# Graph network layers: gather sums, routed experts, edge tensor products

A Trainium2 kernel in raw Bass, and a series of changes to it. Each change is traced through the code, then its result is given.

Nodes are held as 50 tiles of 125 rows, and edges are visited in 440 windows of 256, each tied to one node tile by `net.win_tab`. For each window, indirect gathers on `pool` fetch source rows, the vector engine builds one-hot destination matrices, the tensor engine sums the messages in PSUM, and the vector engine adds the sum to the tile's accumulator. The experts stage ranks tokens per expert, scatters them to a DRAM buffer, runs 162 tiles of a two-matrix Gelu network with weights loaded per tile, and gathers the results back to be weighted. Each phase gives each engine that it uses its own instruction stream, in most cases walked by `for_tiles` or `Fori` over small rings of buffers. Counted semaphores order the streams: a consumer waits for the producer's total, and a producer waits for the count that frees its slot.

## The inputs

The reference program's inputs, by name, type and shape:

~~~text
x: float32 [6250, 256]
src: int32 [100000]
dst: int32 [100000]
edge_attr_4: float32 [100000, 4]
edge_attr_8: float32 [100000, 8]
node_vec1: float32 [6250, 1]
L0_gnn_W_gc: float32 [256, 256]
L0_gnn_b_gc: float32 [256]
L0_gnn_W_res: float32 [256, 256]
L0_gnn_b_res: float32 [256]
L0_gnn_Wg: float32 [256, 64]
L0_gnn_bg: float32 [64]
L0_gnn_w1: float32 [64, 256, 512]
L0_gnn_b1: float32 [64, 512]
L0_gnn_w2: float32 [64, 512, 256]
L0_gnn_b2: float32 [64, 256]
L0_gnn_gamma: float32 [256]
L0_gnn_beta: float32 [256]
L1_gnn_w_neigh: float32 [256, 256]
L1_gnn_w_self: float32 [256, 256]
L1_gnn_b_self: float32 [256]
L2_gnn_W_conv: float32 [256, 128]
L2_gnn_b_conv: float32 [128]
L2_gnn_W_lin: float32 [128, 256]
L2_gnn_b_lin: float32 [256]
L3_gnn_sc_w0: float32 [64, 64]
L3_gnn_sc_w1: float32 [64, 64]
L3_gnn_lin1_w0: float32 [64, 64]
L3_gnn_lin1_w1: float32 [64, 64]
L3_gnn_fc_w1: float32 [8, 64]
L3_gnn_fc_w2: float32 [64, 256]
L3_gnn_lin2_w00: float32 [64, 64]
L3_gnn_lin2_w01: float32 [64, 64]
L3_gnn_lin2_w10: float32 [64, 64]
L3_gnn_lin2_w11: float32 [64, 64]
~~~

## The kernel

This version passes the check below. Parts that the changes do not touch are left out, as marked.

~~~python
from contextlib import ExitStack
import numpy as np
import concourse.bass as bass
from concourse import mybir
F32 = mybir.dt.float32
I32 = mybir.dt.int32
U32 = mybir.dt.uint32
BF16 = mybir.dt.bfloat16
ALU = mybir.AluOpType
ACT = mybir.ActivationFunctionType
AX_X = mybir.AxisListType.X
ds = bass.ds
N = 6250
E = 100000
D = 256
P = 125
T = N // P
Q = 128
WIN = 2 * Q
WPI = 8
WINDOWS = -(-((E + T * (WIN - 1)) // WIN) // WPI) * WPI
EC = E // P
X_EXP = 64
HID = 512
CAP = 1024
MT = -(-((2 * N + X_EXP * (Q - 1)) // Q) // 6) * 6
TOK_ROWS = MT * Q
MUL = 64
LN_EPS = 1e-5
BN_EPS = 1e-5
assert N == P * T and E == P * EC and T % 2 == 0
class Chain:
    def __init__(self, eng, sem, base=0):
        self.eng, self.sem, self.base, self.n = eng, sem, base, 0
    def __call__(self, ins):
        self.n += 1
        ins.then_inc(self.sem, 1)
        self.eng.wait_ge(self.sem, self.base + self.n)
def for_tiles(eng, count, body, ahead=(), ring=2):
    def step(t, b, first, last_b):
        for lead, f in ahead:
# ... lines 42 to 55 left out
    for b in range(ring):
        step(count - ring + b, b, False, b)
def carry_wait(eng, sem):
    eng.sem_inc(sem, 1)
def bc(ap, axis, shape):
    return ap.unsqueeze(axis).broadcast_to(shape)
class Net:
    def __init__(self, nc, ctx, a):
        self.nc, self.a = nc, a
        def sb(name, shape, dt=F32):
            return ctx.enter_context(nc.sbuf_tensor(name, shape, dt))
# ... lines 67 to 87 left out
        self.bank = [ctx.enter_context(nc.psum_tensor(f"bank{i}", [Q, 512], F32)) for i in range(8)]
# ... lines 89 to 93 left out
class Phase:
# ... lines 95 to 105 left out
    def sb(self, name, shape, dt=F32):
        return self.ctx.enter_context(self.nc.sbuf_tensor(f"{self.name}_{name}", shape, dt))
    def sem(self, name):
        sem = self.nc.alloc_semaphore(f"{self.name}_{name}")
        self.net.used.append(sem)
        return sem
# ... lines 112 to 132 left out
def prepare(net):
    nc, a = net.nc, net.a
    COLS = 8
    with net.phase("prep") as ph:
# ... lines 137 to 159 left out
        with ph.block() as block:
            @block.gpsimd
            def _(pool):
                pool.memset(net.ones[:, :], 1.0).then_inc(s_const, 1)
                pool.memset(net.eps[:, :], LN_EPS).then_inc(s_const, 1)
                pool.iota(net.iota_i[:, :], [[1, WINDOWS]], base=0, channel_multiplier=0,
                          allow_small_or_imprecise_dtypes=True).then_inc(s_const, 1)
                pool.iota(net.part_i[:, :], [[0, 2]], base=0, channel_multiplier=1,
                          allow_small_or_imprecise_dtypes=True).then_inc(s_const, 1)
                pool.wait_ge(s_const, 4)
                pool.affine_select(out=net.ident[:, :], in_=net.ones[:, :], compare_op=ALU.is_equal, fill=0.0,
                                   base=0, pattern=[[-1, Q]], channel_multiplier=1).then_inc(s_const, 1)
                pool.affine_select(out=net.tri[:, :], in_=net.ones[:, :], compare_op=ALU.is_ge, fill=0.0,
                                   base=-1, pattern=[[1, Q]], channel_multiplier=-1).then_inc(s_const, 1)
            def load_windows(eng, first, count, sem):
                eng.wait_ge(s_tab, 2)
                with eng.Fori(first, first + count) as w:
                    e0 = eng.value_load(net.win_tab[0:1, ds(WINDOWS + w, 1)], min_val=0, max_val=E)
                    eng.dma_start(edges_w[:, ds(4 * w, 4)],
                                  edge_rows[ds(e0, WIN), :].rearrange("(p j) w -> p (j w)", j=2)).then_inc(sem, 16)
            @block.sync
            def _(sp):
                for k, name in enumerate(("src", "dst")):
                    sp.dma_start(ids[k], a[name].rearrange("(p c) -> p c", c=EC)).then_inc(s_ids[k], 16)
                xv = a["x"].rearrange("(t p) d -> p t d", p=P)
                sp.dma_start(net.x[:, :, :], xv).then_inc(s_x, 16)
                load_windows(sp, 0, WINDOWS // 2, s_win)
                sp.wait_ge(s_x, 16)
            @block.scalar
            def _(act):
                load_windows(act, WINDOWS // 2, WINDOWS // 2, s_win2)
            @block.vector
            def _(dve):
# ... lines 193 to 198 left out
                with dve.Fori(0, EC // COLS) as g:
                    for k in (0, 1):
                        dve.wait_ge(s_used, 2 * g + 1 + k)
                        dve.tensor_tensor(lane_hot[k][:, :, :], bc(lanes[k][:, ds(COLS * g, COLS)], 2, [P, COLS, P]),
                                          bc(net.iota_i[0:P, 0:P], 1, [P, COLS, P]), ALU.is_equal).then_inc(s_hot, 1)
                        dve.tensor_tensor(tile_hot[k][:, :, :], bc(tiles[k][:, ds(COLS * g, COLS)], 2, [P, COLS, T]),
                                          bc(net.iota_i[0:P, 0:T], 1, [P, COLS, T]), ALU.is_equal).then_inc(s_hot, 1)
                dve.wait_ge(s_hist, 2)
                dve.tensor_scalar(net.deg_out[:, :], hist[0][0:P, 0:T], 1.0, None, ALU.max)
# ... lines 208 to 214 left out
                step(dve.tensor_tensor(col[:, 4:5], small[0:T, 1:2], col[:, 1:2], ALU.add))
                dve.tensor_scalar(past[:, :], net.iota_i[0:T, :], col[:, 4:5], None, ALU.is_ge).then_inc(s_past, 1)
                dve.wait_ge(s_sum, 3)
                dve.tensor_scalar(net.win_tab[0:1, 0:WINDOWS], tile_h[0:1, 0:WINDOWS], float(T - 1), None,
# ... lines 219 to 223 left out
                step(dve.tensor_scalar(base_row[:, :], base_h[:, 0:WINDOWS], float(T - 1), float(P),
                                       ALU.min, ALU.mult))
                dve.wait_ge(s_win, 16 * (WINDOWS // 2))
                dve.wait_ge(s_win2, 16 * (WINDOWS // 2))
                got = edges_w[:, :].rearrange("p (w j k) -> p w j k", j=2, k=2)
                dve.tensor_copy(net.src_w[:, :].rearrange("p (w j) -> p w j", j=2), got[:, :, :, 0])
# ... lines 230 to 232 left out
            def _(pe):
# ... lines 234 to 251 left out
                pe.wait_ge(s_past, 1)
                pe.matmul(tile_h[0:1, 0:WINDOWS], net.ones[0:T, 0:1], past[:, :], start=True, stop=True).then_inc(s_sum, 1)
                pe.matmul(first_h[0:1, 0:WINDOWS], col[:, 3:4], past[:, :], start=True, stop=True).then_inc(s_sum, 1)
                pe.matmul(base_h[:, 0:WINDOWS], net.ones[0:T, :], past[:, :], start=True, stop=True).then_inc(s_sum, 1)
def layer_stats(net, tag, factors):
    with net.phase(tag) as ph:
# ... lines 258 to 261 left out
            def _(dve):
                with dve.Fori(0, T) as t:
                    dve.bn_stats(net.stats[:, ds(t, 1), :].rearrange("p a b -> p (a b)"),
                                 net.x[:, ds(t, 1), :].rearrange("p a d -> p (a d)")).then_inc(s_stat, 1)
                dve.wait_ge(s_stat, T)
                for t in range(T):
                    dve.bn_aggr(net.mv[:, t, :], net.stats[:, t, :]).then_inc(s_var, 1)
                step = Chain(dve, s_step)
                dve.wait_ge(s_root, 1)
                step(dve.reciprocal(net.rstd[:, :], net.rstd[:, :]))
                step(dve.scalar_tensor_tensor(net.nmr[:, :], net.mv[:, :, 0], -1.0, net.rstd[:, :],
                                              ALU.mult, ALU.mult))
                factors(step, dve, None, s_own, s_own2)
            @block.scalar
            def _(act):
                act.wait_ge(s_var, T)
                act.activation(net.rstd[:, :], net.mv[:, :, 1], ACT.Sqrt, bias=net.eps[0:P, :]).then_inc(s_root, 1)
                factors(None, None, act, s_own, s_own2)
def node_row(view, t):
    return view[:, ds(t, 1), :].rearrange("p a d -> p (a d)")
def write_table(net, tag, table, scale, bias):
    with net.phase(tag) as ph:
        row = [ph.sb(f"row{b}", [P, D]) for b in (0, 1)]
        s_row, s_out = ph.sem("row"), [ph.sem("out0"), ph.sem("out1")]
        with ph.block() as block:
            @block.scalar
            def _(act):
                def body(t, b, first):
                    if not first:
                        act.wait_ge(s_out[b], (t - b) * 8)
                    act.activation(row[b][:, :], node_row(net.x, t), ACT.Relu, bias=bias[:, ds(t, 1)],
                                   scale=scale[:, ds(t, 1)]).then_inc(s_row, 1)
                for_tiles(act, T, body)
            @block.sync
            def _(sp):
                def body(t, b, first):
                    sp.wait_ge(s_row, t + 1)
                    sp.dma_start(table[ds(P * t, P), :], row[b][:, :]).then_inc(s_out[b], 16)
                for_tiles(sp, T, body)
                for b in (0, 1):
                    sp.wait_ge(s_out[b], 16 * (T // 2))
def aggregate(net, tag, table, width, clear=None):
    acc = net.acc_view(width)
    SLOTS = 2 * WPI
    GROUPS = WPI // 2
    STEPS = WINDOWS // WPI
    LEAD = 2
    with net.phase(tag) as ph:
# ... lines 310 to 317 left out
        with ph.block() as block:
            @block.gpsimd
            def _(pool):
                with pool.Fori(0, STEPS) as i:
                    for g in range(GROUPS):
                        pool.wait_ge(s_idx, GROUPS * i + g + 1)
                        carry_wait(pool, s_idle)
                        for r in range(4 * g, 4 * g + 4):
                            pool.indirect_dma_start(
                                out=msg[r][:, :], out_offset=None, in_=table[:, :],
                                in_offset=bass.IndirectOffsetOnAxis(ap=idx[g][:, r % 4:r % 4 + 1], axis=0),
                            ).then_inc(s_msg[r], 16)
            @block.vector
            def _(dve):
                def stage(i, g):
                    dve.wait_ge(s_sum, WPI * i + 2 * g + 2)
                    dve.tensor_copy(idx[g][:, :].bitcast(F32),
                                    net.src_w[:, ds(2 * WPI * i + 4 * g, 4)].bitcast(F32)).then_inc(s_idx, 1)
                    for r in range(4 * g, 4 * g + 4):
                        dve.tensor_scalar(hot[r][:, :], net.iota_i[:, 0:P],
                                          net.dst_w[:, ds(2 * WPI * i + r, 1)], None,
                                          ALU.is_equal).then_inc(s_hot, 1)
                def add(i, w):
                    tile = dve.value_load(net.win_tab[0:1, ds(WPI * i + w, 1)], min_val=0, max_val=T - 1)
                    dve.wait_ge(s_sum, WPI * i + w + 1 + WPI)
                    dve.wait_ge(s_add, WPI * i + w + 1)
                    row = node_row(acc, tile)
                    dve.tensor_tensor(row, row, net.bank[w][0:P, 0:width], ALU.add).then_inc(s_add, 1)
                def steps(i, last):
                    for g in range(GROUPS):
# ... lines 348 to 362 left out
            def _(pe):
                pe.sem_inc(s_sum, WPI)
                with pe.Fori(0, STEPS) as i:
                    for w in range(WPI):
                        for r in (2 * w, 2 * w + 1):
                            pe.wait_ge(s_hot, SLOTS * i + r + 1)
                            pe.wait_ge(s_msg[r], 16 * i + 16)
                            mm = pe.matmul(net.bank[w][0:P, 0:width], hot[r][:, :], msg[r][:, :],
                                           start=(r % 2 == 0), stop=(r % 2 == 1))
                        mm.then_inc(s_sum, 1)
            if clear is not None:
                @block.scalar
                def _(act):
                    act.activation(zero[:, :], net.iota_i[:, 0:1].broadcast_to([Q, 6 * D]), ACT.Copy,
                                   scale=0.0).then_inc(s_zero, 1)
                @block.sync
                def _(sp):
                    sp.wait_ge(s_zero, 1)
                    with sp.Fori(0, MT // 6) as g:
                        sp.dma_start(clear[ds(6 * Q * g, 6 * Q), :].rearrange("(p r) d -> p (r d)", p=Q),
                                     zero[:, :]).then_inc(s_filled, 16)
                    sp.wait_ge(s_filled, 16 * (MT // 6))
def node_stage(net, tag, chunks, load, stage, products, finish, steps=0, store=None):
    with net.phase(tag) as ph:
# ... lines 387 to 394 left out
        with ph.block() as block:
            @block.sync
            def _(sp):
                load(sp, ph, s_w)
                if store:
                    def body(t, b, first):
                        sp.wait_ge(s_finished, t + 1)
                        store(sp, t, b).then_inc(s_stored[b], 16)
                    for_tiles(sp, T, body)
                    for b in (0, 1):
                        sp.wait_ge(s_stored[b], 16 * (T // 2))
            @block.scalar
            def _(act):
                def body(t, b, first):
                    if not first:
                        act.wait_ge(s_turned, t - 1)
                    stage(act, t, rows[b]).then_inc(s_staged, 1)
                for_tiles(act, T, body)
            @block.tensor
            def _(pe):
# ... lines 415 to 420 left out
                def body(t, b, first):
                    pe.wait_ge(s_copied, t + 1)
                    if not first:
                        pe.wait_ge(s_finished, t - 1)
                    products(pe, cols[b], product[b]).then_inc(s_product, 1)
                pe.wait_ge(s_w, 16 * loads)
                for_tiles(pe, T, body, ahead=((1, turn),))
            @block.vector
            def _(dve):
# ... lines 430 to 433 left out
                def body(t, b, first):
                    dve.wait_ge(s_product, t + 1)
                    if store and not first:
                        dve.wait_ge(s_stored[b], (t - b) * 8)
                    step = Chain(dve, s_step, t * steps)
                    finish(dve, step, t, b, product[b]).then_inc(s_finished, 1)
                    assert step.n == steps
                dve.wait_ge(s_w, 16 * loads)
                for_tiles(dve, T, body, ahead=((1, copy),))
def loader(*items):
# ... lines 444 to 460 left out
def experts(net, buf, outb, exp_row):
    nc, a = net.nc, net.a
    xm = net.acc_view(D)
    with ExitStack() as ctx:
        def sb(name, shape, dt=F32):
            return ctx.enter_context(nc.sbuf_tensor(f"moe_{name}", shape, dt))
# ... lines 467 to 475 left out
        s_idle = nc.alloc_semaphore("route_idle")
# ... lines 477 to 483 left out
        def finish(dve, step, t, b, po):
# ... lines 485 to 489 left out
            dve.tensor_copy(node_row(val, t), top[:, 0:2])
            e = node_row(exp_of, t)
            step(dve.tensor_copy(e, top_i[:, 0:2]))
            m = node_row(mask, t)
            step(dve.tensor_scalar(m, net.iota_i[0:P, 0:X_EXP], exp_of[:, ds(t, 1), 0], None, ALU.is_equal))
            return dve.scalar_tensor_tensor(m, net.iota_i[0:P, 0:X_EXP], exp_of[:, ds(t, 1), 1], m,
                                            ALU.is_equal, ALU.add)
        node_stage(net, "route", 2, loader(
            ("wg", [Q, 2, X_EXP], lambda w: [(w[:, :, :], in_chunks(a["L0_gnn_Wg"]))]),
            ("bg", [P, X_EXP], lambda w: [(w[:, :], row_of(a["L0_gnn_bg"]))])), stage, products, finish, steps=5)
        with net.phase("rank") as ph:
            carry, place, junk = ph.sb("carry", [P, X_EXP]), ph.sb("place", [P, X_EXP]), ph.sb("junk", [P, 2, X_EXP])
            counts, col, coli = ph.sb("counts", [P, X_EXP]), ph.sb("col", [X_EXP, 8]), ph.sb("coli", [X_EXP, 1], I32)
            past, tiles_bc, start = ph.sb("past", [X_EXP, MT]), ph.sb("tiles_bc", [X_EXP, P]), ph.sb("start", [P, X_EXP])
            place_of, diff = ph.sb("place_of", [P, T, 2]), ph.sb("diff", [P, T])
            pick = net.acc[:, T * D:T * D + 2 * T * X_EXP].rearrange("p (n e) -> p n e", e=X_EXP)
            s_rank, s_used, s_step = ph.sem("rank"), ph.sem("used"), ph.sem("step")
            s_counts, s_cnt, s_tiles, s_end, s_past = (ph.sem("counts"), ph.sem("cnt"), ph.sem("tiles"),
                                                       ph.sem("end"), ph.sem("past"))
            s_rows, s_diff, s_exp, s_zero = ph.sem("rows"), ph.sem("diff"), ph.sem("exp"), ph.sem("zero")
            small, exp_h, start_h = net.bank[2], net.bank[3], net.bank[4]
            with ph.block() as block:
                @block.tensor
                def _(pe):
                    def body(t, b, first):
                        if not first:
                            pe.wait_ge(s_used, t - 1)
                        m = node_row(mask, t)
                        pe.matmul(net.bank[b][0:P, 0:X_EXP], net.tri[0:P, 0:P], m, start=True, stop=True)
                        pe.matmul(net.bank[b][0:P, X_EXP:2 * X_EXP], net.ones[0:P, 0:P], m,
                                  start=True, stop=True).then_inc(s_rank, 1)
# ... lines 521 to 530 left out
                def _(act):
                    act.wait_ge(s_diff, 1)
                    act.activation(gate[:, :, 1], diff[:, :], ACT.Exp).then_inc(s_exp, 1)
                @block.vector
                def _(dve):
                    dve.tensor_tensor(diff[:, :], val[:, :, 1], val[:, :, 0], ALU.subtract).then_inc(s_diff, 1)
                    dve.memset(carry[:, :], 0.0).then_inc(s_zero, 1)
                    dve.wait_ge(s_zero, 1)
                    def body(t, b, first):
                        step = Chain(dve, s_step, t)
                        dve.wait_ge(s_rank, t + 1)
                        if not (isinstance(t, int) and t == 0):
                            dve.wait_ge(s_used, t)
                        step(dve.tensor_tensor(place[:, :], net.bank[b][0:P, 0:X_EXP], carry[:, :], ALU.add))
                        for k in (0, 1):
                            dve.scalar_tensor_tensor(junk[:, k, :], net.iota_i[0:P, 0:X_EXP], exp_of[:, ds(t, 1), k],
                                                     place[:, :], ALU.is_equal, ALU.mult,
                                                     accum_out=rank[:, ds(t, 1), k])
                        dve.tensor_tensor(carry[:, :], net.bank[b][0:P, X_EXP:2 * X_EXP], carry[:, :],
                                          ALU.add).then_inc(s_used, 1)
                    for_tiles(dve, T, body)
                    step = Chain(dve, s_step, T)
                    dve.tensor_reduce(counts[:, :], mask[:, :, :].rearrange("p t e -> p e t"), AX_X, ALU.add).then_inc(s_counts, 1)
                    dve.wait_ge(s_cnt, 1)
                    step(dve.tensor_scalar(col[:, 0:1], small[0:X_EXP, 0:1], float(CAP), None, ALU.min))
# ... lines 556 to 558 left out
                    step(dve.tensor_tensor(col[:, 4:5], small[0:X_EXP, 1:2], col[:, 1:2], ALU.add))
                    dve.tensor_scalar(past[:, :], net.iota_i[0:X_EXP, 0:MT], col[:, 4:5], None, ALU.is_ge).then_inc(s_past, 1)
                    step(dve.tensor_scalar(start[:, :], start_h[0:P, 0:X_EXP], float(Q), None, ALU.mult))
                    dve.wait_ge(s_rows, 1)
# ... lines 563 to 578 left out
        with net.phase("send") as ph:
# ... lines 580 to 583 left out
            with ph.block() as block:
                @block.scalar
                def _(act):
                    def body(t, b, first):
                        if not first:
                            act.wait_ge(s_sent[b], (t - b) * 16)
                        act.activation(row[b][:, :], node_row(xm, t), ACT.Copy).then_inc(s_row, 1)
                    for_tiles(act, T, body)
                @block.vector
                def _(dve):
                    def body(t, b, first):
                        if not first:
                            dve.wait_ge(s_sent[b], (t - b) * 16)
                        dve.tensor_copy(to[b][:, :].bitcast(F32), node_row(put, t).bitcast(F32)).then_inc(s_to, 1)
                    for_tiles(dve, T, body)
                @block.gpsimd
                def _(pool):
                    def body(t, b, first):
                        pool.wait_ge(s_row, t + 1)
                        pool.wait_ge(s_to, t + 1)
                        carry_wait(pool, s_idle)
                        for k in (0, 1):
                            pool.indirect_dma_start(
                                out=buf[:, :], out_offset=bass.IndirectOffsetOnAxis(ap=to[b][:, k:k + 1], axis=0),
                                in_=row[b][:, :], in_offset=None, bounds_check=TOK_ROWS - 1, oob_is_err=False,
                            ).then_inc(s_sent[b], 16)
                    for_tiles(pool, T, body)
                    for b in (0, 1):
                        pool.wait_ge(s_sent[b], 16 * T)
        with net.phase("ffn") as ph:
            R = 3
            KD, KH = D // Q, HID // Q
            free = net.acc_full[:, T * D:2 * T * D]
            w1 = [free[:, r * D * HID // Q:(r + 1) * D * HID // Q].rearrange("p (c n) -> p c n", c=KD) for r in range(R)]
            w2 = [free[:, (R + r) * D * HID // Q:(R + r + 1) * D * HID // Q].rearrange("p (c n) -> p c n", c=KH)
                  for r in range(R)]
            b1 = [ph.sb(f"b1_{r}", [Q, KH]) for r in range(R)]
            b2 = [ph.sb(f"b2_{r}", [Q, D]) for r in range(R)]
            rows = [ph.sb(f"rows{r}", [Q, D]) for r in range(R)]
            cols = [ph.sb(f"cols{r}", [Q, KD, Q]) for r in (0, 1)]
            hid = [ph.sb(f"hid{r}", [Q, KH, Q]) for r in (0, 1)]
            res = [ph.sb(f"res{r}", [Q, D]) for r in (0, 1)]
            turned, hidden, product = net.bank[0:2], net.bank[2:4], net.bank[4:6]
            s_w = [ph.sem(f"w{r}") for r in range(R)]
            s_in = [ph.sem(f"in{r}") for r in range(R)]
            s_turned, s_copied, s_hidden, s_gelu = ph.sem("turned"), ph.sem("copied"), ph.sem("hidden"), ph.sem("gelu")
            s_product, s_res, s_stored = ph.sem("product"), ph.sem("res"), [ph.sem("st0"), ph.sem("st1")]
            RING = 6
            with ph.block() as block:
                @block.sync
                def _(sp):
                    def body(t, b, first):
                        e = sp.value_load(exp_tab[0:1, ds(t, 1)], min_val=0, max_val=X_EXP - 1)
                        r = b % R
                        if not (first and b < R):
                            sp.wait_ge(s_product, t - R + 1)
                        sp.dma_start(w1[r][:, :, :].rearrange("p c n -> p (c n)"),
                                     a["L0_gnn_w1"][ds(e, 1)].rearrange("e (p c) n -> p (e c n)", c=KD)).then_inc(s_w[r], 16)
                        sp.dma_start(w2[r][:, :, :].rearrange("p c n -> p (c n)"),
                                     a["L0_gnn_w2"][ds(e, 1)].rearrange("e (p c) n -> p (e c n)", c=KH)).then_inc(s_w[r], 16)
                    for_tiles(sp, MT, body, ring=RING)
                @block.gpsimd
                def _(pool):
                    def body(t, b, first):
                        e = pool.value_load(exp_tab[0:1, ds(t, 1)], min_val=0, max_val=X_EXP - 1)
                        r = b % R
                        if not (first and b < R):
                            pool.wait_ge(s_res, t - R + 1)
                        pool.dma_start(rows[r][:, :], buf[ds(Q * t, Q), :]).then_inc(s_in[r], 16)
                        pool.dma_start(b1[r][:, :], a["L0_gnn_b1"][ds(e, 1)].rearrange("e (p c) -> p (e c)", c=KH)).then_inc(s_in[r], 16)
                        pool.dma_start(b2[r][:, :], a["L0_gnn_b2"][ds(e, 1)].broadcast_to([Q, D])).then_inc(s_in[r], 16)
                    for_tiles(pool, MT, body, ring=RING)
                def loaded(eng, sem, each, t, b):
                    eng.wait_ge(sem[b % R], each * ((t - b) * (RING // R) // RING if isinstance(t, int)
                                                    else (t - b) // R) + each * (b // R + 1))
                @block.tensor
                def _(pe):
                    def turn(t, b, first):
                        loaded(pe, s_in, 48, t, b)
                        if not (first and b < 2):
                            pe.wait_ge(s_copied, t - 1)
                        for c in range(KD):
                            mm = pe.transpose(turned[b % 2][:, c * Q:(c + 1) * Q], rows[b % R][:, c:D:KD], net.ident[:, :])
                        mm.then_inc(s_turned, 1)
                    def up(t, b, first):
                        loaded(pe, s_w, 32, t, b)
                        pe.wait_ge(s_copied, t + 1)
                        if not (first and b < 2):
                            pe.wait_ge(s_gelu, t - 1)
                        for j in range(KH):
                            for c in range(KD):
                                mm = pe.matmul(hidden[b % 2][:, j * Q:(j + 1) * Q], w1[b % R][:, c, j:HID:KH],
                                               cols[b % 2][:, c, :], start=(c == 0), stop=(c == KD - 1))
                        mm.then_inc(s_hidden, 1)
                    def down(t, b, first):
                        pe.wait_ge(s_gelu, t + 1)
                        if not (first and b < 2):
                            pe.wait_ge(s_res, t - 1)
                        for j in range(KH):
                            mm = pe.matmul(product[b % 2][:, 0:D], hid[b % 2][:, j, :], w2[b % R][:, j, :],
                                           start=(j == 0), stop=(j == KH - 1))
                        mm.then_inc(s_product, 1)
                    for_tiles(pe, MT, down, ahead=((2, turn), (1, up)), ring=RING)
                @block.scalar
                def _(act):
                    def body(t, b, first):
                        act.wait_ge(s_hidden, t + 1)
                        loaded(act, s_in, 48, t, b)
                        if not (first and b < 2):
                            act.wait_ge(s_product, t - 1)
                        for j in range(KH):
                            ins = act.activation(hid[b % 2][:, j, :], hidden[b % 2][:, j * Q:(j + 1) * Q], ACT.Gelu,
                                                 bias=b1[b % R][:, j:j + 1])
                        ins.then_inc(s_gelu, 1)
# ... lines 698 to 711 left out
                    def body(t, b, first):
                        dve.wait_ge(s_product, t + 1)
                        loaded(dve, s_in, 48, t, b)
                        if not (first and b < 2):
                            dve.wait_ge(s_stored[b % 2], 8 * (t - b % 2))
                        dve.tensor_tensor(res[b % 2][:, :], product[b % 2][:, 0:D], b2[b % R][:, :], ALU.add).then_inc(s_res, 1)
                    for_tiles(dve, MT, body, ahead=((2, copy),), ring=RING)
        with net.phase("take") as ph:
            R = 2
# ... lines 721 to 726 left out
                def _(pool):
                    def body(t, b, first):
                        pool.wait_ge(s_of, t + 1)
                        carry_wait(pool, s_idle)
                        for k in (0, 1):
                            pool.indirect_dma_start(
                                out=got[b][k][:, :], out_offset=None, in_=outb[:, :],
                                in_offset=bass.IndirectOffsetOnAxis(ap=of[b][:, k:k + 1], axis=0),
                            ).then_inc(s_got[b], 16)
                    for_tiles(pool, T, body)
# ... lines 737 to 742 left out
                    def body(t, b, first):
                        dve.wait_ge(s_got[b], (t - b) * 16 + 32)
                        step = Chain(dve, s_step, t)
                        y = node_row(xm, t)
                        step(dve.scalar_tensor_tensor(y, got[b][0][:, :], gate[:, ds(t, 1), 0], y, ALU.mult, ALU.add))
                        dve.scalar_tensor_tensor(y, got[b][1][:, :], gate[:, ds(t, 1), 1], y,
                                                 ALU.mult, ALU.add).then_inc(s_y, 1)
                    for_tiles(dve, T, body, ahead=((1, ahead),))
def batch_norm(net):
# ... lines 752 to 755 left out
    with net.phase("bn") as ph:
# ... lines 757 to 762 left out
        with ph.block() as block:
            @block.sync
            def _(sp):
                sp.dma_start(gamma[:, :], row_of(a["L0_gnn_gamma"])).then_inc(s_w, 16)
                sp.dma_start(beta[:, :], row_of(a["L0_gnn_beta"])).then_inc(s_w, 16)
            @block.tensor
            def _(pe):
                for k in (0, 1):
                    pe.wait_ge(s_part, k + 1)
                    pe.matmul(net.bank[k][0:P, 0:D], net.ones[0:P, 0:P], part[:, :], start=True, stop=True).then_inc(s_all, 1)
            @block.scalar
            def _(act):
                act.wait_ge(s_yc, 1)
                act.activation(sq, y, ACT.Square).then_inc(s_sq, 1)
                act.wait_ge(s_var, 1)
                act.activation(scale[:, :], scale[:, :], ACT.Sqrt).then_inc(s_root, 1)
            @block.vector
            def _(dve):
# ... lines 781 to 787 left out
                dve.wait_ge(s_all, 2)
                dve.tensor_scalar(scale[:, :], net.bank[1][0:P, 0:D], 1.0 / N, BN_EPS, ALU.mult, ALU.add).then_inc(s_var, 1)
                dve.wait_ge(s_root, 1)
                step(dve.reciprocal(scale[:, :], scale[:, :]))
                dve.wait_ge(s_w, 32)
                step(dve.tensor_tensor(scale[:, :], scale[:, :], gamma[:, :], ALU.mult))
                step(dve.tensor_tensor(y, y, bc(scale[:, :], 1, wide), ALU.mult))
                step(dve.tensor_tensor(y, y, bc(beta[:, :], 1, wide), ALU.add))
                step(dve.tensor_tensor(net.x[:, :, :], net.x[:, :, :], y, ALU.add))
BL = 8
def tensor_product_edges(net, table):
    nc, a = net.nc, net.a
    acc = net.acc_view(2 * D)
    R = 8
    HALVES = 2 * WINDOWS
    with net.phase("tp") as ph:
# ... lines 804 to 818 left out
        fc2_of = (0, 2, 3, 1)
        def window(h, b):
            return (h - b % 2) // 2
        def fresh(first, b, n):
            return first and b < n
        with ph.block() as block:
            @block.sync
            def _(sp):
# ... lines 827 to 829 left out
                def body(h, b, first):
                    if b % 2:
                        return
                    w = b // 2
                    e0 = sp.value_load(net.win_tab[0:1, ds(WINDOWS + window(h, b), 1)], min_val=0, max_val=E)
                    if not fresh(first, b, R):
                        sp.wait_ge(s_half, h - R + 2)
                    sp.dma_start(attr[w][:, :, :].rearrange("p j k -> p (j k)"),
                                 a["edge_attr"][ds(e0, WIN), :].rearrange("(p j) k -> p (j k)", j=2)).then_inc(s_attr[w], 16)
                    sp.dma_start(scal[w][:, :], a["edge_scal_t"][:, ds(e0, WIN)]).then_inc(s_attr[w], 16)
                for_tiles(sp, HALVES, body, ring=R)
            @block.gpsimd
            def _(pool):
                def body(h, b, first):
                    if b % 2 == 0:
                        pool.wait_ge(s_idx, h + 2)
                        carry_wait(pool, s_idle)
                    pool.indirect_dma_start(
                        out=src[b][:, :], out_offset=None, in_=table[:, :],
                        in_offset=bass.IndirectOffsetOnAxis(ap=idx[b // 2][:, b % 2:b % 2 + 1], axis=0)).then_inc(s_src[b], 16)
                for_tiles(pool, HALVES, body, ring=R)
            @block.scalar
            def _(act):
                def hidden(h, b, first):
                    if b % 2:
                        return
                    w = (b // 2) % 2
                    act.wait_ge(s_z, h + 2)
                    if not fresh(first, b, 4):
                        act.wait_ge(s_w, h - 2)
                    act.activation(hid[w][:, :], zb[w][0:MUL, 0:WIN], ACT.Silu, scale=8 ** -0.5).then_inc(s_hid, 2)
                def body(h, b, first):
                    act.wait_ge(s_hot, h + 1)
                    act.wait_ge(s_attr[b // 2], 4 * (h - b) + 32)
                    if not fresh(first, b, 2):
                        act.wait_ge(s_half, h - 1)
                    for c in range(4):
                        ins = act.activation(hots[b % 2][:, c, :], hot[b][:, :], ACT.Copy,
                                             scale=attr[b // 2][:, b % 2, c:c + 1])
                    ins.then_inc(s_hots, 1)
                for_tiles(act, HALVES, body, ahead=((2, hidden),), ring=R)
            @block.tensor
            def _(pe):
                def first_product(h, b, first):
# ... lines 874 to 877 left out
                    if not fresh(first, b, 4):
                        pe.wait_ge(s_hid, h - 2)
                    pe.matmul(zb[w % 2][0:MUL, 0:WIN], fc1[:, :], scal[w][:, :], start=True, stop=True).then_inc(s_z, 2)
                def second_product(h, b, first):
                    j = b % 2
                    pe.wait_ge(s_hid, h - j + 2)
                    if not fresh(first, b, 2):
                        pe.wait_ge(s_msg, h - 1)
                    pe.matmul(wb[j][:, 0:4 * MUL], hid[(b // 2) % 2][:, j:WIN:2], fc2[:, :, :].rearrange("p b n -> p (b n)"),
                              start=True, stop=True).then_inc(s_w, 1)
                def body(h, b, first):
                    j, w = b % 2, (b // 2) % 2
                    if j == 0 and not fresh(first, b, 4):
                        pe.wait_ge(s_add, h - 2)
                    pe.wait_ge(s_msg, h + 1)
                    pe.wait_ge(s_hots, h + 1)
                    m = msg[j]
                    out = ab[w][0:P, :].rearrange("p (b n) -> p b n", n=MUL)
                    pe.matmul(out[:, 0:4, :], hots[j][:, 0, :], m[:, 0:4, :], start=(j == 0), stop=False,
                              skip_group_check=True)
                    for c in range(3):
                        mm = pe.matmul(out[:, 4 + c:8:3 - c, :], hots[j][:, 1 + c, :], m[:, 4:6 + c:1 + c, :],
                                       start=False, stop=(j == 1 and c == 2), skip_group_check=True)
                    mm.then_inc(s_half, 1)
                pe.wait_ge(s_fc, 16 * 5)
                pe.wait_ge(s_fcs, 2)
                for_tiles(pe, HALVES, body, ahead=((4, first_product), (1, second_product)), ring=R)
            @block.vector
            def _(dve):
                dve.memset(net.acc[:, :], 0.0).then_inc(s_zero, 1)
                dve.wait_ge(s_fc, 16 * 5)
                dve.tensor_scalar(fc2[:, 0:3, :], fc2[:, 0:3, :], 1.679 * MUL ** -0.5, None, ALU.mult).then_inc(s_fcs, 1)
                dve.tensor_scalar(fc2[:, 3, :], fc2[:, 3, :], 1.679 * MUL ** -0.5 * 3 ** -0.5, None, ALU.mult).then_inc(s_fcs, 1)
                def stage(h, b, first):
                    if b % 2 == 0:
                        if not fresh(first, b, R):
                            dve.wait_ge(s_half, h - R + 2)
                        dve.tensor_copy(idx[b // 2][:, :].bitcast(F32),
                                        net.src_w[:, ds(h, 2)].bitcast(F32)).then_inc(s_idx, 2)
                    dve.tensor_scalar(hot[b][:, :], net.iota_i[:, 0:P], net.dst_w[:, ds(h, 1)], None,
                                      ALU.is_equal).then_inc(s_hot, 1)
                def add(h, w_index, w, very_first):
                    tile = dve.value_load(net.win_tab[0:1, ds(w_index, 1)], min_val=0, max_val=T - 1)
                    dve.wait_ge(s_half, h + 2)
                    if not very_first:
                        dve.wait_ge(s_add, h)
                    row = node_row(acc, tile)
                    dve.tensor_tensor(row, row, ab[w][0:P, :], ALU.add).then_inc(s_add, 2)
                def body(h, b, first):
                    j = b % 2
                    dve.wait_ge(s_src[b], 2 * (h - b) + 16)
                    dve.wait_ge(s_w, h + 1)
                    if not fresh(first, b, 2):
                        dve.wait_ge(s_half, h - 1)
                    m = msg[j][:, :, :]
                    wv = wb[j][:, 0:4 * MUL].rearrange("p (b n) -> p b n", n=MUL)
                    sv = src[b][:, :].rearrange("p (b n) -> p b n", n=MUL)
                    dve.tensor_tensor(m[:, 0:8:4, :], wv[:, 0:2, :], sv[:, 0:1, :].broadcast_to([Q, 2, MUL]), ALU.mult)
                    quad = m.rearrange("p (g k) n -> p g k n", g=2)[:, :, 1:4, :]
                    dve.tensor_tensor(quad, bc(wv[:, 2:4, :], 2, [Q, 2, 3, MUL]),
                                      bc(sv[:, 1:4, :], 1, [Q, 2, 3, MUL]), ALU.mult).then_inc(s_msg, 1)
                    if j == 0 and not fresh(first, b, 2):
                        add(h - 2, window(h, b) - 1, (b // 2 + 1) % 2, fresh(first, b, 4))
                dve.wait_ge(s_zero, 1)
                for_tiles(dve, HALVES, body, ahead=((4, stage),), ring=R)
                add(2 * WINDOWS - 2, WINDOWS - 1, (WINDOWS - 1) % 2, False)
def dram(nc, name, shape, dt=F32):
    return nc.dram_tensor(name, shape, dt, kind="Internal").ap()
def gnn_kernel(nc, a, out):
    with ExitStack() as ctx:
        net = Net(nc, ctx, a)
        table0, table1 = dram(nc, "table0", [N, D]), dram(nc, "table1", [N, D])
        table2, table3 = dram(nc, "table2", [N, D // 2]), dram(nc, "table3", [N, D])
        buf, outb = dram(nc, "token_rows", [TOK_ROWS, D]), dram(nc, "expert_rows", [TOK_ROWS, D])
        prepare(net)
# ... lines 953 to 1013 left out
        with ExitStack() as c2:
            row2 = [c2.enter_context(nc.sbuf_tensor(f"row2_{b}", [P, half], F32)) for b in (0, 1)]
# ... lines 1016 to 1030 left out
        with ExitStack() as c2:
            b_conv = c2.enter_context(nc.sbuf_tensor("b_conv", [P, half], F32))
# ... lines 1033 to 1050 left out
        with ExitStack() as c3:
            row3 = [c3.enter_context(nc.sbuf_tensor(f"row3_{b}", [P, D], F32)) for b in (0, 1)]
# ... lines 1053 to 1079 left out
        with ExitStack() as c4:
            row4 = [c4.enter_context(nc.sbuf_tensor(f"row4_{b}", [P, D], F32)) for b in (0, 1)]
# ... lines 1082 to 1107 left out
def scale_and_bias(net, acc, own, b_conv):
    half = D // 2
    with net.phase("gcn") as ph:
        s_w, s_step = ph.sem("w"), ph.sem("step")
        with ph.block() as block:
            @block.sync
            def _(sp):
                sp.dma_start(b_conv[:, :], row_of(net.a["L2_gnn_b_conv"])).then_inc(s_w, 16)
            @block.vector
            def _(dve):
                step = Chain(dve, s_step)
                wide = [P, T, half]
                step(dve.tensor_tensor(acc, acc, own, ALU.add))
                step(dve.tensor_tensor(acc, acc, bc(net.ra[:, :], 2, wide), ALU.mult))
                dve.wait_ge(s_w, 16)
                step(dve.tensor_tensor(acc, acc, bc(b_conv[:, :], 1, wide), ALU.add))
def load_node_attr(net):
    with net.phase("attr") as ph:
        s_w, s_t = ph.sem("w"), ph.sem("t")
        rows = ph.sb("rows", [T, P])
        with ph.block() as block:
            @block.sync
            def _(sp):
                sp.dma_start(rows[:, :], net.a["node_vec1"].rearrange("(t p) k -> t (p k)", p=P)).then_inc(s_w, 16)
            @block.tensor
            def _(pe):
                pe.wait_ge(s_w, 16)
                pe.transpose(net.bank[0][0:P, 0:T], rows[:, :], net.ident[0:T, 0:T]).then_inc(s_t, 1)
            @block.vector
            def _(dve):
                dve.wait_ge(s_t, 1)
                dve.tensor_copy(net.rc[:, :], net.bank[0][0:P, 0:T])
_OUT_SHAPE = (N, D)
def kernel(**inputs):
# ... lines 1142 to 1165 left out
    a = {name: nc.dram_tensor(f"in_{name}_dram", v.shape, mybir.dt.from_np(v.dtype), kind="ExternalInput").ap()
         for name, v in arrays.items()}
    out = nc.dram_tensor("out_0_dram", _OUT_SHAPE, F32, kind="ExternalOutput").ap()
# ... lines 1169 to 1172 left out
~~~

## The check

Each version is built for the chip and then run in the instruction-level simulator with its race detector on. The run must end, and the outputs must be finite and agree with the reference within bounds. A version can fail by a data race (a PSUM bank conflict among them), a semaphore race, a deadlock, NaN or inf, wrong values, a read of memory that it has not written, or a refusal by the build. The simulator fills memory that was never written with NaN and refuses most reads of bytes that still belong to an earlier tile.

## Change 1, to the kernel above

~~~diff
--- before.py
+++ after.py
@@ -842,7 +842,7 @@
             def _(pool):
                 def body(h, b, first):
                     if b % 2 == 0:
-                        pool.wait_ge(s_idx, h + 2)
+                        pool.wait_ge(s_idx, window(h, b) + 1)
                         carry_wait(pool, s_idle)
                     pool.indirect_dma_start(
                         out=src[b][:, :], out_offset=None, in_=table[:, :],
~~~

In `tensor_product_edges`, the `pool` body now waits for `s_idx` to reach `window(h, b) + 1` instead of `h + 2` before the even-slot gathers. Two things are to be checked: whether that `s_idx` value is reached only after `stage` has written `idx[b // 2]` for this window, and whether `src[b]` is refilled only after the products of its previous gather have read it.

`stage` runs on the vector queue and at each even `b` copies `net.src_w[:, ds(h, 2)]` into `idx[b // 2]` with `.then_inc(s_idx, 2)`. After window w's copy the count is 2w + 2, while the wait on `pool` now asks for w + 1. Window 0 asks for 1, which its own copy supplies. Window 1, at h = 2, asks for 2, and window 0's copy has already raised `s_idx` to 2. `carry_wait` only increments `s_idle`. The gather into `src[2]` therefore reads `idx[1]` with nothing ordering it behind the copy that writes `idx[1]`.

The refill of `src[b]` is tied to its readers through `stage`: from h = 8 it waits for `s_half` at `h - R + 2`, and `s_half` follows `s_msg`, which follows the multiplies that read `src[b]`. At h = 8 the wait on `pool` is 5, met by window 2's copy at 6, and that first-round copy waits for no `s_half`. So `src[0]` is unprotected too, but the unordered read of `idx[1]` comes earlier, at h = 2.

Verdict: it fails with a data race.

Result: the version failed with a data race.

~~~text
RaceCondition: Single-core race (core 0)
READ(tp_idx1) without proper synchronization with prior op WRITE(tp_idx1) which is DVE instruction #7454, but this READ is only synchronized with DVE instructions through #7451.
Prior Instruction I-7799 : DVE TensorCopy out=[dt.float32@tp_idx1_set:[[2, 128], [1, 2]]] in=[dt.float32@src_w_set+2:[[880, 128], [1, 2]]]  update:S[tp_idx]+=2
Current Instruction I-7140 :  PL DMACopy out=[dt.float32@tp_src2_set:[[256, 128], [1, 256]]] in=[dt.float32@table3_set:[[256, 6250], [1, 256]], dt.int32@tp_idx1_set:[[2, 128], [1, 1]], R[Pool_last_index_7138]] queue=qPoolDynamic mode=Copy oob_is_err=True cce_op=AluOpType.bypass single_packet=False ant_dge_precooked=False  update:S[tp_src2]+=16
~~~

## Change 2, to the kernel above

~~~diff
--- before.py
+++ after.py
@@ -640,7 +640,7 @@
                         sp.dma_start(w1[r][:, :, :].rearrange("p c n -> p (c n)"),
                                      a["L0_gnn_w1"][ds(e, 1)].rearrange("e (p c) n -> p (e c n)", c=KD)).then_inc(s_w[r], 16)
                         sp.dma_start(w2[r][:, :, :].rearrange("p c n -> p (c n)"),
-                                     a["L0_gnn_w2"][ds(e, 1)].rearrange("e (p c) n -> p (e c n)", c=KH)).then_inc(s_w[r], 16)
+                                     a["L0_gnn_w2"][ds(e, 1)].rearrange("e (p c) n -> p (e c n)", c=KH)).then_inc(s_w[r], 32)
                     for_tiles(sp, MT, body, ring=RING)
                 @block.gpsimd
                 def _(pool):
@@ -666,7 +666,7 @@
                             mm = pe.transpose(turned[b % 2][:, c * Q:(c + 1) * Q], rows[b % R][:, c:D:KD], net.ident[:, :])
                         mm.then_inc(s_turned, 1)
                     def up(t, b, first):
-                        loaded(pe, s_w, 32, t, b)
+                        loaded(pe, s_w, 48, t, b)
                         pe.wait_ge(s_copied, t + 1)
                         if not (first and b < 2):
                             pe.wait_ge(s_gelu, t - 1)
~~~

The `w2[r]` load now adds 32 to `s_w[r]` instead of 16, and `up` passes 48 instead of 32 to `loaded` for that semaphore. Two things are to be checked: whether `s_w[b % R]` reaches the awaited count only when both `w1` and `w2` have landed, and whether 48 equals what `sp` adds on every visit to a slot, in both halves of the ring.

On each visit to slot r, `sp` issues the `w1[r]` load adding 16 and the `w2[r]` load adding 32, together 48. Past the first three tiles it first waits for `s_product` at `t - R + 1`, which needs `down` of tile t - 3, and the tensor queue reaches that only after `up` of tile t - 3 has passed its own wait. So while `up` waits, `s_w[b % R]` holds complete earlier visits plus parts of this one's 48. The Trainium skill's DMA page says that the sequencer adds the excess above 16 and that only the full count means landed. The last 48 needs every engine's share of both loads.

In `loaded`, `RING // R` is 2. With t - b = 6n, the constant branch gives 48 * (12n // 6) and the loop branch 48 * (6n // 3), both 96n. The last term adds 48 for `b` 0 to 2 and 96 for `b` 3 to 5. Tile 10 has b = 4 and waits for 96 + 96 = 192, which is four visits (tiles 1, 4, 7, 10) at 48 each. Both halves of the ring match.

Verdict: it passes the check.

Result: the version passed the check.

## Change 3, on top of change 2

~~~diff
--- before.py
+++ after.py
@@ -611,7 +611,7 @@
                     for b in (0, 1):
                         pool.wait_ge(s_sent[b], 16 * T)
         with net.phase("ffn") as ph:
-            R = 3
+            R = RING = 6
             KD, KH = D // Q, HID // Q
             free = net.acc_full[:, T * D:2 * T * D]
             w1 = [free[:, r * D * HID // Q:(r + 1) * D * HID // Q].rearrange("p (c n) -> p c n", c=KD) for r in range(R)]
@@ -628,7 +628,6 @@
             s_in = [ph.sem(f"in{r}") for r in range(R)]
             s_turned, s_copied, s_hidden, s_gelu = ph.sem("turned"), ph.sem("copied"), ph.sem("hidden"), ph.sem("gelu")
             s_product, s_res, s_stored = ph.sem("product"), ph.sem("res"), [ph.sem("st0"), ph.sem("st1")]
-            RING = 6
             with ph.block() as block:
                 @block.sync
                 def _(sp):
@@ -654,8 +653,7 @@
                         pool.dma_start(b2[r][:, :], a["L0_gnn_b2"][ds(e, 1)].broadcast_to([Q, D])).then_inc(s_in[r], 16)
                     for_tiles(pool, MT, body, ring=RING)
                 def loaded(eng, sem, each, t, b):
-                    eng.wait_ge(sem[b % R], each * ((t - b) * (RING // R) // RING if isinstance(t, int)
-                                                    else (t - b) // R) + each * (b // R + 1))
+                    eng.wait_ge(sem[b], each // R * (t - b) + each)
                 @block.tensor
                 def _(pe):
                     def turn(t, b, first):
~~~

The `ffn` phase sets `R` and `RING` both to 6, giving each ring position its own buffers and load semaphores, and `loaded` now waits on `sem[b]` for `each // R * (t - b) + each`. Two things are to be checked: whether that expression equals the running totals of `s_in[b]` and `s_w[b]` at every `t`, and whether six `w1` and six `w2` views fit inside `free`.

In `pool` each tile adds 16 three times to `s_in[r]`, for `rows`, `b1` and `b2`, and in `sp` it adds 16 and 32 to `s_w[r]`: 48 on each. With `R` and `RING` both 6, `b % R` is `b`, so slot b is visited once per round and holds 48(n + 1) after round n. `48 // R` is exactly 8 and t - b is 6n, so the wait is 8 * 6n + 48, the same total for a constant `t` and for a loop value. Refills stay behind their readers: `sp` waits for `s_product` at t - 5, which covers `up` and `down` of tile t - 6. `pool` waits for `s_res` at t - 5, which follows that tile's transposes, Gelu and bias add.

`free` spans `T * D` = 50 * 256 = 12800 columns. One view takes `D * HID // Q` = 1024. The six `w1` views fill columns 0 to 6143, and the six `w2` views, starting at `(R + r)` * 1024, fill 6144 to 12287. All twelve are disjoint and end 512 columns short of the limit.

Verdict: it passes the check.

Result: the version passed the check.

## Change 4, on top of change 2

~~~diff
--- before.py
+++ after.py
@@ -666,7 +666,7 @@
                             mm = pe.transpose(turned[b % 2][:, c * Q:(c + 1) * Q], rows[b % R][:, c:D:KD], net.ident[:, :])
                         mm.then_inc(s_turned, 1)
                     def up(t, b, first):
-                        loaded(pe, s_w, 48, t, b)
+                        loaded(pe, s_w, 32, t, b)
                         pe.wait_ge(s_copied, t + 1)
                         if not (first and b < 2):
                             pe.wait_ge(s_gelu, t - 1)
~~~

In `up`, the per-visit count passed to `loaded` for `s_w` goes from 48 to 32, while the loads of `w1` and `w2` keep adding 16 and 32. Two things are to be checked: whether the first-visit wait on `s_w[b % R]` implies that both `w1` and `w2` have landed, and whether the wait on later visits implies the same for that visit's loads.

On the first visit to slot 0, `sp` starts the `w1[0]` load, which adds 16 to `s_w[0]`, and then the `w2[0]` load, which adds 32. `up` for tile 0 calls `loaded(pe, s_w, 32, t, b)`, which is a wait for 32 * 0 + 32 = 32. The second load's increment alone is 32, as much as this wait asks for. The Trainium skill's DMA page says that completion is not FIFO per issuing engine, and also that for an increment above 16 the sequencer adds the excess itself. That excess of 16 plus the 16 from `w1[0]` can make 32 with `w2[0]` not landed. The wait on `s_w[0]` can pass on different sets of increments and proves neither load.

Later visits drift further. Each visit adds 48 while the awaited total grows by 32. Visit 2, tile 3, waits for 64, so 16 more than visit 1's 48 is enough. Visit 3, tile 6, waits for 96, which the increments of the first two visits supply by themselves. The first wait is already ambiguous, so the fault appears at tile 0.

Verdict: it fails with a semaphore race.

Result: the version failed with a semaphore race.

~~~text
SemaphoreRace: PE (I-2977) waits for semaphore $189 ffn_w0 >= 32, which can be met by SP (I-2189) (incremented it to 16), SP (I-2190) (incremented it to 48) and also by SP (I-2190) (incremented it to 48): on hardware the wait may pass after either.
~~~

## Change 5, on top of change 3

~~~diff
--- before.py
+++ after.py
@@ -664,7 +664,7 @@
                             mm = pe.transpose(turned[b % 2][:, c * Q:(c + 1) * Q], rows[b % R][:, c:D:KD], net.ident[:, :])
                         mm.then_inc(s_turned, 1)
                     def up(t, b, first):
-                        loaded(pe, s_w, 48, t, b)
+                        loaded(pe, s_w, 32, t, b)
                         pe.wait_ge(s_copied, t + 1)
                         if not (first and b < 2):
                             pe.wait_ge(s_gelu, t - 1)
~~~

In `up`, the `each` passed to `loaded` for `s_w` goes from 48 to 32, so the wait becomes `32 // R * (t - b) + 32`. Two things are to be checked: whether the first-round value of `s_w[b]` is reached only when both `w1` and `w2` have landed, and whether `32 // R * (t - b)` covers all that `sp` added to `s_w[b]` in earlier rounds.

For tile 0, `sp` issues two loads against `s_w[0]`: `w1[0]` with 16 and `w2[0]` with 32, a total of 48. `up` now waits for `32 // R * (t - b) + 32`, which at t = b = 0 is 32. The `w2[0]` load's increment alone is 32, as much as this wait asks for, and the Trainium skill's DMA page says that completion is not FIFO per issuing engine. That page also has the sequencer add the excess over 16, so 16 from `w1[0]` plus that excess can reach 32 before `w2[0]` has landed. Passing the wait on `s_w[0]` therefore does not identify which matrix is present.

For earlier rounds, `32 // R` is 5, since 32 is not divisible by 6, and t - b is 6n, so the term is 30n where `sp` has added 48n. Round 1 waits for 62, and the 14 beyond round 0's 48 is less than either load gives. Round 2 waits for 92, below the 96 of rounds 0 and 1, so it does not wait for its own loads at all. The ambiguous first-round wait is met before these shortfalls.

Verdict: it fails with a semaphore race.

Result: the version failed with a semaphore race.

~~~text
SemaphoreRace: PE (I-2983) waits for semaphore $189 ffn_w0 >= 32, which can be met by SP (I-2189) (incremented it to 16), SP (I-2190) (incremented it to 48) and also by SP (I-2190) (incremented it to 48): on hardware the wait may pass after either.
~~~
